# A change to a kernel

A Trainium2 kernel in raw Bass. Each change is traced through the code before it is run; then its result is given, and at the end why.

## The inputs

The reference program's inputs, by name, type and shape:

~~~text
x: float32 [50000, 128]
src: int32 [25000]
dst: int32 [25000]
edge_attr_64: float32 [25000, 64]
edge_weight: float32 [25000]
L0_gnn_W1: float32 [128, 128]
L0_gnn_b1: float32 [128]
L0_gnn_W2: float32 [128, 128]
L0_gnn_b2: float32 [128]
L1_gnn_Wqk: float32 [128, 128]
L1_gnn_bqk: float32 [128]
L1_gnn_Wv: float32 [128, 128]
L1_gnn_bv: float32 [128]
L1_gnn_Wo: float32 [128, 128]
L1_gnn_bo: float32 [128]
L1_gnn_gamma: float32 [128]
L1_gnn_beta: float32 [128]
L2_gnn_We1: float32 [320, 32]
L2_gnn_be1: float32 [32]
L2_gnn_We2: float32 [32, 128]
L2_gnn_be2: float32 [128]
L2_gnn_Wn1: float32 [256, 64]
L2_gnn_bn1: float32 [64]
L2_gnn_Wn2: float32 [64, 128]
L2_gnn_bn2: float32 [128]
L3_gnn_W: float32 [128, 128]
L3_gnn_b: float32 [128]
L3_gnn_gamma: float32 [128]
L3_gnn_beta: float32 [128]
~~~

## The kernel

This version passes the check below. Parts that the changes do not touch are left out, as marked.

~~~python
import math
from contextlib import ExitStack, contextmanager
import concourse.bass as bass
from concourse import mybir
F32 = mybir.dt.float32
BF16 = mybir.dt.bfloat16
F16 = mybir.dt.float16
I32 = mybir.dt.int32
ALU = mybir.AluOpType
ACT = mybir.ActivationFunctionType
AX_X = mybir.AxisListType.X
P = 128
D = 128
# ... lines 14 to 16 left out
G = 4
NT = 200
EP = NT * P
NGE = NT // G
LOW_STEP = 2 * G * P
NHI, LO_BITS, NLO = 98, 9, 512
NN = NHI * NLO
# ... lines 24 to 26 left out
NGN = NN // (P * G)
HW = D + 8
XW = D + HW
COPY = 4096
TW = 132
RW = 260
# ... lines 33 to 46 left out
Z_COLS = Z_VALID + NGE
def pipeline(eng, n, parts, slots=2):
    parts = [(p + (0,))[:3] for p in parts]
    deep = max(lag for _, lag, _ in parts)
    looped = (n - deep) // slots * slots
    def step(k):
        for part, lag, more in parts:
            if 0 <= k - lag < n + more:
                part(k - lag, (k - lag) % slots)
    for k in range(deep):
        step(k)
    with eng.Fori(0, looped - slots + 1, slots) as i:
        for k in range(deep, deep + slots):
            for part, lag, _ in parts:
                part(i + (k - lag), (k - lag) % slots)
    for k in range(deep + looped, max(n + lag + more for _, lag, more in parts)):
        step(k)
# ... lines 64 to 89 left out
def build(nc, t, debug):
    root = ExitStack()
    with root:
        def dram(name, shape):
            return nc.dram_tensor(name, shape, F32, kind="ExternalOutput" if debug else "Internal").ap()
        meta_d = dram("meta_d", (NN, 8))
        sum1_d = dram("sum1_d", (NN + G * P, D))
        x1_d = dram("x1_d", (NX, D))
        n_d = dram("n_d", (NN, XW))
        sum_d = dram("sum_d", (NGE * P, G * P))
        src_d = dram("src_d", (EP,))
# ... lines 101 to 107 stand in the diff
        def sb(name, shape, dt=F32, ctx=root):
            return ctx.enter_context(nc.sbuf_tensor(f"{name}_{stage[0]}", shape, dt))
        def sem(name):
            return nc.alloc_semaphore(f"{name}_{stage[0]}")
        @contextmanager
        def phase():
# ... lines 114 to 128 left out
        table_src = sb("table_src", [P, NT], I32)
# ... lines 130 to 144 left out
        urow = sb("urow", [1, 2 * TW])
# ... lines 146 to 151 left out
        passed = {n: sem("passed_" + n) for n in ("pool", "dve", "act", "pe", "sp")}
        def hold(name, eng, s, value):
            eng.wait_ge(s, value)
            eng.sem_inc(passed[name], 1)
        def rows_of(table, g, width, first=0):
            return table[bass.ds(g * (G * P) + first, G * P), 0:width].rearrange("(j p) f -> p j f", p=P)
# ... lines 158 to 165 left out
        def summing_parts(dve, st, tmp, root, rs, nb, link, mixed, rooted, inverted, scaled):
# ... lines 167 to 197 left out
        def gather(pool, out, table, index, s):
            pool.indirect_dma_start(out=out, out_offset=None, in_=table,
                                    in_offset=bass.IndirectOffsetOnAxis(ap=index, axis=0)).then_inc(s, 16)
# ... lines 201 to 204 left out
        with phase() as c:
# ... lines 206 to 215 left out
            before = sb("before", [NT // 2, 2], I32, c)
# ... lines 217 to 234 left out
            neg, root, rs, nb = (sb(n, [P, 2, G], F32, c) for n in ("neg", "root", "rs", "nb"))
# ... lines 236 to 254 left out
            loads, zeroed, zero_ready, vec, columns_ps, columns_in, weights_ps, act_link, rows_out, x_copied, \
                hot_ready, lows_ready, hot_used, deg_ready, root_ready, totals_ready, offsets_ps, meta_ready, meta_out, \
                groups_ready, cols_ready, cols_ps, set_up, firsts_ready = (sem(n) for n in (
# ... lines 258 to 260 left out
            ms_in = [sem(f"ms_in{s}") for s in range(2)]
            q = [{n: sem(f"c{conv}_{n}") for n in (
# ... lines 263 to 266 left out
            er_in, bc_in, sums_out, sums_back, bcd_in, bcs_in = (
                [[sem(f"c{conv}_{n}{s}") for s in range(2)] for conv in range(2)]
# ... lines 269 to 294 left out
            with nc.Block() as block:
                @block.sync
                def _(sp):
# ... lines 298 to 306 left out
                    for s in range(2):
                        for conv in range(2):
                            sp.sem_inc(sums_out[conv][s], 16)
                    sp.wait_ge(rows_out, 48)
                    def stages(conv):
                        e = q[conv]
                        def load_bc(g, s):
# ... lines 314 to 338 left out
                    sp.wait_ge(zeroed, 16 * (NN // (P * 28) + 1))
# ... lines 340 to 342 left out
                def _(pool):
# ... lines 344 to 350 left out
                    def stages(conv):
# ... lines 352 to 363 left out
                        if conv == 0:
                            pool.wait_ge(zeroed, 16 * (NN // (P * 28) + 1))
                        else:
                            pool.wait_ge(x_copied, 16 * (NX // COPY))
                        def scatter(g, s):
# ... lines 369 to 378 left out
                            pool.sem_inc(e["landed"], 1)
                        pool.sem_inc(e["landed"], 2)
# ... lines 381 to 384 left out
                def _(pe):
# ... lines 386 to 407 left out
                    pe.sem_inc(hot_used, 2)
                    pe.wait_ge(set_up, 1)
# ... lines 410 to 421 left out
                    def stages(conv):
                        e = q[conv]
                        pe.sem_inc(e["sums_ps"], 2)
                        pe.sem_inc(e["he_ps"], 2)
                        pe.sem_inc(e["comb_ps"], 2)
# ... lines 427 to 480 left out
                def _(act):
# ... lines 482 to 495 left out
                    act.dma_start(sum1_d[NN:NN + G * P, :].rearrange("(p r) f -> p (r f)", p=P), zero_rows[:, 0:G * D]).then_inc(
# ... lines 497 to 502 left out
                    act.wait_ge(set_up, 1)
                    def signs(g, s):
                        hold("act", act, hot_used, g + 1)
                        for j in range(G):
                            last = nc.scalar.activation(lows[:, s, 0, j, :], iota[:, :], ACT.Sign,
                                                        bias=split["ls"][:, bass.ds(g * G + j, 1)])
                        last.then_inc(lows_ready, 1)
                    def stages(conv):
                        e = q[conv]
                        act.sem_inc(e["h_ready"], 2)
                        act.sem_inc(e["sums_in"], 2)
                        act.sem_inc(e["he_ready"], 1)
                        act.sem_inc(e["add_ready"], 2)
# ... lines 516 to 563 left out
                def _(dve):
# ... lines 565 to 578 left out
                    nc.vector.tensor_scalar(edge_cols[:, 0, 64:64 + NGE], dstF[:, G:NT + 1:G], last_row, None, ALU.mult).then_inc(
# ... lines 580 to 590 left out
                    dve.sem_inc(groups_ready, 1)
# ... lines 592 to 609 left out
                    dve.sem_inc(set_up, 1)
# ... lines 611 to 624 left out
                    dve.sem_inc(firsts_ready, 1)
# ... lines 626 to 692 left out
                    def stages(conv):
                        e = q[conv]
                        dve.sem_inc(e["mask_ready"], 2)
                        dve.sem_inc(e["reach_ready"], 2)
                        dve.sem_inc(e["combine_ready"], 2)
# ... lines 698 to 712 left out
                        def scales(g, s):
# ... lines 714 to 716 left out
                            nc.vector.tensor_tensor(nb[:, s, :], neg[:, s, :], rs[:, s, :], ALU.mult).then_inc(e["scaled"], 1)
# ... lines 718 to 755 left out
                        if conv == 0:
# ... lines 757 to 759 left out
                            dve.sem_inc(cols_ready, 1)
                            finalize()
                            dve.wait_ge(zeroed, 16 * (NN // (P * 28) + 1))
# ... lines 763 to 765 left out
                        def reached(g, s):
# ... lines 767 to 776 left out
                            if conv == 0:
# ... lines 778 to 784 left out
                                dve.sem_inc(e["combine_ready"], 1)
# ... lines 786 to 817 left out
        with phase() as c:
# ... lines 819 to 824 left out
            root, rs, nb = (sb(n, [P, S8, G], F32, c) for n in ("root", "rs", "nb"))
# ... lines 826 to 829 left out
            sum_link, mixed, rooted, inverted, scaled, summed, set_up, set_link, of_ready, x1_ps, h_ready, tail_ready, row_ready = (sem(f"nd_{n}") for n in (
                    "sum_link", "mixed", "rooted", "inverted", "scaled", "summed", "set_up", "set_link", "of_ready", "x1_ps",
                    "h_ready", "tail_ready", "row_ready"))
            rows_in, stored = ([sem(f"nd_{n}{s}") for s in range(S8)] for n in ("rows_in", "stored"))
            with nc.Block() as block:
                @block.sync
                def _(sp):
                    for s in range(S8):
                        sp.sem_inc(stored[s], 16)
                    def load(g, s):
                        sp.wait_ge(stored[s], (g - s) * 2 + 16)
                        sp.dma_start(T[:, s, :, HW:XW], node_rows_of(x1_d, g, D)).then_inc(rows_in[s], 16)
                        sp.dma_start(mt[:, s, :, :], node_rows_of(meta_d, g, 8)).then_inc(rows_in[s], 16)
                    def store(g, s):
                        hold("sp", sp, row_ready, g + S8 + 1)
                        sp.wait_ge(tail_ready, g + 1)
                        sp.dma_start(node_rows_of(n_d, g, XW), T[:, s, :, :]).then_inc(stored[s], 16)
                    pipeline(sp, NGN, [(load, 0), (store, 5)], S8)
                    for s in range(S8):
                        sp.wait_ge(stored[s], 16 * ((NGN - s + S8 - 1) // S8) + 16)
                @block.vector
                def _(dve):
# ... lines 852 to 855 left out
                    nc.vector.scalar_tensor_tensor(out=last_bias[:, :], in0=he_last[1][:, :], scalar=not_bias[:, :],
                                                   in1=only_bias[:, :], op0=ALU.mult, op1=ALU.add).then_inc(set_up, 1)
                    dve.sem_inc(row_ready, S8)
# ... lines 859 to 869 left out
                    differences, squares, total, inverse, weighting, offset = summing_parts(
                        dve, st, tmp, root, rs, nb, sum_link, mixed, rooted, inverted, scaled)
                    pipeline(dve, NGN, [(stats, 0), (inverse, 1), (rows_summed, 0), (differences, 0), (offset, 1), (squares, 0),
                                        (total, 0), (biased, 2)], S8)
                @block.scalar
                def _(act):
                    act.preload_act_table(ACT.Sqrt)
                    act.wait_ge(set_up, 1)
                    def of(g, s):
                        hold("act", act, row_ready, g + 1)
# ... lines 880 to 884 left out
                    def relus(g, s):
                        act.wait_ge(scaled, g + 1)
                        for j in range(G):
                            last = nc.scalar.activation(T[:, s, j, 0:D], bank[s][:, j * P:(j + 1) * P], ACT.Relu,
                                                        bias=nb[:, s, j:j + 1], scale=rs[:, s, j:j + 1])
                        last.then_inc(h_ready, 1)
                    roots = rooting(act, tmp, root, mixed, rooted)
                    pipeline(act, NGN, [(of, 0), (relus, 2), (roots, 1), (tails, 1)], S8)
                @block.tensor
                def _(pe):
# ... lines 895 to 901 left out
                                                    of_group[0:NGN + 1, s, :], start=False, stop=True, skip_group_check=True)
                        last.then_inc(x1_ps, 1)
                    pipeline(pe, NGN, [(x1, 0)], S8)
        with phase() as c:
            S8 = 8
            xs = sb("xs", [P, S8, G, XW], F32, c)
            xd = sb("xd", [P, S8, G, XW], F32, c)
            hd = xd[:, :, :, 0:D]
            x2 = sb("x2", [P, 4, G, D], F32, c)
            B, late = 2 * G, 5
            nt = sb("nt", [P, 4, B, XW], F32, c)
            bc = sb("bc", [P, 4, G * P], F32, c)
            st = sb("st", [P, S8, B + G, 6], F32, c)
            tmp = sb("tmp", [P, 2, 3, B + G], F32, c)
            root, rs, nb = (sb(n, [P, S8, B + G], F32, c) for n in ("root", "rs", "nb"))
            sum_link, mixed, rooted, inverted = (sem(f"at_{n}") for n in ("sum_link", "mixed", "rooted", "inverted"))
            hdT, attT = (sb(n, [P, 2, G * P], F32, c) for n in ("hdT", "attT"))
            junk = sb("junk", [P, G, D + 1], F32, c)
            score, e, rden = (sb(n, [P, S8, G], F32, c) for n in ("score", "e", "rden"))
            same = sb("same", [P, 4, G, P], F32, c)
            sums = sb("sums", [P, 4, G, TW], F32, c)
            summed2, scaled, indexed, weighted, hdT_ps, hdT_in, r_ps, clip_link, score_ready, \
                e_ready, same_ready, sum_ps, sum_in, set_up, attT_ps, attT_in, o_ps, o_used, rden_ready, row_link, z_ready, \
                x2_link, x2_ready = (sem(f"at_{n}") for n in (
                    "summed2", "scaled", "indexed", "weighted", "hdT_ps", "hdT_in", "r_ps",
                    "clip_link", "score_ready", "e_ready", "same_ready", "sum_ps", "sum_in", "set_up", "attT_ps",
                    "attT_in", "o_ps", "o_used", "rden_ready", "row_link", "z_ready", "x2_link", "x2_ready"))
            rows_in = [sem(f"at_rows_in{s}") for s in range(S8)]
            first_in = [sem(f"at_first_in{s}") for s in range(4)]
            nb_link, n_summed, nz_ready, nx_link, nx_ready = (sem(f"at_{n}") for n in (
                "nb_link", "n_summed", "nz_ready", "nx_link", "nx_ready"))
            n_in, n_stored = ([sem(f"at_{n}{s}") for s in range(4)] for n in ("n_in", "n_stored"))
            bc_in, stored = ([sem(f"at_{n}{s}") for s in range(4)] for n in ("bc_in", "stored"))
            hdT_p, rp, sum_p, attT_p, o_p = bank[0], [bank[1], bank[2]], bank[3], bank[4], [bank[5], bank[6]]
            def count8(g, s, dmas):
                return (g - s) * (2 * dmas) + 16 * dmas
            def count4(g, s):
                return (g - s % 4) * 4 + 16
            def chunk_of(table, g, width):
                return table[bass.ds(g * (B * P), B * P), 0:width].rearrange("(p j) f -> p j f", p=P)
            with nc.Block() as block:
                @block.gpsimd
                def _(pool):
                    pool.wait_ge(set_up, 1)
                    def src_used(g, s):
                        hold("pool", pool, sum_in, g * G + G + 1)
                    def dst_used(g, s):
                        hold("pool", pool, x2_ready, g + 1)
                    def rows(g, s):
                        for j in range(G):
                            edges = g * G + j
                            gather(pool, xs[:, s, j, :], n_d, srcI[:, edges:edges + 1], rows_in[s])
                            gather(pool, xd[:, s, j, :], n_d, dstI[:, edges:edges + 1], rows_in[s])
                    def exps(g, s):
                        hold("pool", pool, score_ready, g + 2)
                        nc.gpsimd.tensor_tensor(e[:, s, :], base[:, :], score[:, s, :], ALU.pow).then_inc(e_ready, 1)
                    unrolled(NGE, [(exps, 3), (src_used, S8), (dst_used, S8), (rows, 0)], S8)
                @block.sync
                def _(sp):
                    def bc_used(g, s):
                        sp.wait_ge(same_ready, g + 1)
                    def load_bc(g, s):
                        sp.dma_start(bc[:, s % 4, :], dst_d[bass.ds(g * (G * P), G * P)].partition_broadcast(P)).then_inc(
                            bc_in[s % 4], 16)
                    def first_used(g, s):
                        hold("sp", sp, sum_in, g * G + G + 1)
                    def load_first(g, s):
                        load_carry(sp, g, s).then_inc(first_in[s % 4], 16)
                    def store(g, s):
                        sp.wait_ge(x2_ready, g + 1)
                        sp.dma_start(rows_of(x2_d, g, D, NN), x2[:, s % 4, :, :]).then_inc(stored[s % 4], 16)
                    def load_nodes(g, s):
                        sp.wait_ge(n_stored[s % 4], count4(g, s))
                        sp.dma_start(nt[:, s % 4, :, :], chunk_of(n_d, g, XW)).then_inc(n_in[s % 4], 16)
                    def store_nodes(g, s):
                        sp.wait_ge(nx_ready, g + 1)
                        sp.dma_start(chunk_of(x2_d, g, D), nt[:, s % 4, :, 0:D]).then_inc(n_stored[s % 4], 16)
                    pipeline(sp, NGE, [(bc_used, 4), (load_bc, 0), (load_nodes, 0, -1), (first_used, 6), (load_first, 2), (store, 8),
                                       (store_nodes, 3, -1)], S8)
                    for s in range(4):
                        sp.wait_ge(n_stored[s], 16 * ((NGE - 1 - s + 3) // 4) + 16)
                        sp.wait_ge(stored[s], 16 * ((NGE - s + 3) // 4) + 16)
                @block.vector
                def _(dve):
                    nc.vector.memset(st[:, :, :, :], 0.0)
                    nc.vector.memset(sums[:, 3, G - 1, :], 0.0).then_inc(sum_in, 1)
                    dve.wait_ge(sum_in, 1)
                    dve.sem_inc(set_up, 1)
                    dve.sem_inc(score_ready, 1)
                    dve.sem_inc(o_used, 2)
                    for s in range(4):
                        dve.sem_inc(stored[s], 16)
                        dve.sem_inc(n_stored[s], 16)
                    def indices(g, s):
                        dve.wait_ge(rows_in[s], count8(g, s, 2 * G))
                        nc.vector.tensor_copy(table_src[:, bass.ds(g * G, G)], xs[:, s, :, D + M_INDEX])
                        nc.vector.tensor_copy(table_dst[:, bass.ds(g * G, G)], xd[:, s, :, D + M_INDEX])
                        nc.vector.tensor_copy(ginv_dst[:, bass.ds(g * G, G)], xd[:, s, :, D + M_GINV])
                        nc.vector.tensor_copy(w_src[:, bass.ds(g * G, G)], xs[:, s, :, D + M_GINV])
                    def scores(g, s):
                        dve.wait_ge(r_ps, g + 1)
                        for j in range(G):
                            last = nc.vector.scalar_tensor_tensor(
                                out=junk[:, j, :], in0=rp[j // 2][:, (j % 2) * TW:(j % 2) * TW + D + 1], scalar=float(D) ** -0.5,
                                in1=xs[:, s, j, 0:D + 1], op0=ALU.mult, op1=ALU.mult, accum_out=score[:, s, j:j + 1])
# ... lines 1007 to 1009 left out
                    def sames(g, s):
                        dve.wait_ge(bc_in[s % 4], count4(g, s))
                        equal_rows(same[:, s % 4, :, :], bc[:, s % 4, :], g).then_inc(same_ready, 1)
# ... lines 1013 to 1035 left out
                    def added(g, s):
                        dve.wait_ge(stored[s % 4], count4(g, s))
# ... lines 1038 to 1041 left out
                    differences, squares, total, inverse, weighting, offset = summing_parts(
                        dve, st, tmp, root, rs, nb, sum_link, mixed, rooted, inverted, scaled)
                    def nodes_biased(g, s):
                        dve.wait_ge(n_in[s % 4], count4(g, s))
# ... lines 1046 to 1062 left out
                    pipeline(dve, NGE, [(nodes_biased, 1, -1), (denominator, 6), (inverse, 2, late), (attended, 6), (offset, 2, late),
# ... lines 1064 to 1068 left out
                def _(act):
                    act.preload_act_table(ACT.Sqrt)
                    act.wait_ge(set_up, 1)
# ... lines 1072 to 1080 left out
                    def total(j):
                        def part(g, s):
                            act.wait_ge(sum_ps, g * G + j + 1)
                            nc.scalar.activation(sums[:, s % 4, j, 0:D + 1], sum_p[:, 0:D + 1], ACT.Copy).then_inc(sum_in, 1)
# ... lines 1085 to 1088 left out
                    def normed(g, s):
                        act.wait_ge(scaled, g + late + 1)
                        at = (s + late) % S8
                        for j in range(G):
                            last = nc.scalar.activation(hd[:, s, j, :], hd[:, s, j, :], ACT.Identity,
                                                        bias=nb[:, at, B + j:B + j + 1],
# ... lines 1095 to 1097 left out
                    def nodes_normed(half):
                        def part(g, s):
                            act.wait_ge(scaled, g + 1)
                            for j in range(half * G, half * G + G):
                                last = nc.scalar.activation(nt[:, s % 4, j, 0:D], nt[:, s % 4, j, 0:D], ACT.Identity,
                                                            bias=nb[:, s, j:j + 1], scale=rs[:, s, j:j + 1])
# ... lines 1104 to 1109 left out
                def _(pe):
                    pe.wait_ge(set_up, 1)
# ... lines 1112 to 1124 left out
                    def total(j):
                        def part(g, s):
                            if j == 0:
                                pe.wait_ge(same_ready, g + 1)
                                pe.wait_ge(first_in[s % 4], count4(g, s))
# ... lines 1130 to 1148 left out
                    pipeline(pe, NGE, [(total(0), 4), (product, 2), (total(1), 4), (attended, 5), (total(2), 4),
                                       (transposes, 1), (total(3), 4), (output, 5)], S8)
        with phase() as c:
# ... lines 1152 to 1155 left out
            xs, hs, sums = (sb(n, [P, 4, G, D], F32, c) for n in ("xs", "hs", "sums"))
# ... lines 1157 to 1161 left out
            root, rs, nb = (sb(n, [P, S8, norms], F32, c) for n in ("root", "rs", "nb"))
            sum_link, mixed, rooted, inverted = (sem(f"mlp_{n}") for n in ("sum_link", "mixed", "rooted", "inverted"))
# ... lines 1164 to 1168 left out
            same = sb("same", [P, 2, G, P], F32, c)
            x3 = sb("x3", [P, 4, G, D], F32, c)
            nx = sb("nx", [P, 4, B, D], F32, c)
            nv = sb("nv", [P, 4, B, TW], F32, c)
            nm = sb("nm", [P, 4, B, 8], F32, c)
            nd_ready = sem("mlp_nd_ready")
            n_summed, n_summed3, nh_ready, nx_ready, tails_ready, nv_ready = (sem(f"mlp_{n}") for n in (
                "n_summed", "n_summed3", "nh_ready", "nx_ready", "tails_ready", "nv_ready"))
            n_in, nx_stored, nv_stored = ([sem(f"mlp_{n}{s}") for s in range(4)] for n in ("n_in", "nx_stored", "nv_stored"))
            summed, scaled, h_ready, hT_ps, hsT_in, hdT_in, hid_ps, hid_in, msg_ps, msg_in, \
                nhid_ps, nhid_in, nmsg_ps, nmsg_in, same_ready, sum_ps, sum_in, set_up, r_link, x3_ready = (
                    sem(f"mlp_{n}") for n in (
                        "summed", "scaled", "h_ready", "hT_ps", "hsT_in", "hdT_in",
                        "hid_ps", "hid_in", "msg_ps", "msg_in", "nhid_ps", "nhid_in", "nmsg_ps", "nmsg_in", "same_ready",
                        "sum_ps", "sum_in", "set_up", "r_link", "x3_ready"))
            tail_link, weighted = sem("mlp_tail_link"), sem("mlp_weighted")
            rows_in = [sem(f"mlp_rows_in{s}") for s in range(S8)]
            ef_in, bc_in, stored = ([sem(f"mlp_{n}{s}") for s in range(4)] for n in ("ef_in", "bc_in", "stored"))
            first_in = [sem(f"mlp_first_in{s}") for s in range(4)]
            hs_p, hd_p, hid_p, msg_p, nhid_p, nmsg_p, sum_p = bank[0], bank[1], bank[2], bank[3], bank[4], bank[5], bank[6]
            def count4(g, s, dmas=1):
                return (g - s % 4) * (4 * dmas) + 16 * dmas
            def chunk_of(table, g, first, width):
                return table[bass.ds(g * (B * P), B * P), first:first + width].rearrange("(p j) f -> p j f", p=P)
            def count8(g, s, dmas):
                return (g - s) * (2 * dmas) + 16 * dmas
            with nc.Block() as block:
                @block.gpsimd
                def _(pool):
                    pool.wait_ge(set_up, 1)
                    def src_used(g, s):
                        hold("pool", pool, h_ready, g + 1)
                    def dst_used(g, s):
                        hold("pool", pool, x3_ready, g + 1)
                    def rows(g, s):
                        for j in range(G):
                            edges = g * G + j
                            gather(pool, xs[:, s % 4, j, :], x2_d, table_src[:, edges:edges + 1], rows_in[s])
                            gather(pool, xd[:, s, j, :], x2_d, table_dst[:, edges:edges + 1], rows_in[s])
                    unrolled(NGE, [(src_used, 4), (dst_used, S8), (rows, 0)], S8)
                @block.sync
                def _(sp):
# ... lines 1211 to 1214 left out
                    def bc_used(g, s):
                        sp.wait_ge(same_ready, g + 1)
                    def load_bc(g, s):
                        sp.dma_start(bc[:, s % 4, :], dst_d[bass.ds(g * (G * P), G * P)].partition_broadcast(P)).then_inc(
                            bc_in[s % 4], 16)
                    def first_used(g, s):
                        hold("sp", sp, sum_in, g * G + G + 1)
                    def load_first(g, s):
# ... lines 1223 to 1237 stand in the diff
                        sp.dma_start(chunk_of(r_d, g, D, TW), nv[:, s % 4, :, :]).then_inc(nv_stored[s % 4], 16)
                        sp.dma_start(chunk_of(v_d, g, 0, TW), nv[:, s % 4, :, :]).then_inc(nv_stored[s % 4], 16)
                    pipeline(sp, NGE, [(load_nodes, 0, -1), (ef_used, 5), (load_ef, 1), (bc_used, 6), (load_bc, 2), (first_used, 8), (load_first, 4),
# ... lines 1241 to 1247 stand in the diff
                    nc.vector.memset(nhid[64:65, :, :], 1.0)
                    nc.vector.memset(nv[:, :, :, D + 2:TW], 0.0)
                    nc.vector.tensor_copy(own_tail[:, :, 1], seg_end[:, :])
                    nc.vector.tensor_tensor(w_src[:, :], w_src[:, :], ew[:, :], ALU.mult)
                    nc.vector.tensor_tensor(rg_dst[:, :], ginv_dst[:, :], seg_end[:, :], ALU.mult).then_inc(tail_link, 1)
                    dve.wait_ge(tail_link, 1)
                    nc.vector.tensor_tensor(own_tail[:, :, 0], rg_dst[:, :], ginv_dst[:, :], ALU.mult).then_inc(tail_link, 1)
                    dve.wait_ge(tail_link, 2)
                    nc.vector.memset(st[:, :, :, :], 0.0)
                    nc.vector.memset(sums[:, 3, G - 1, :], 0.0).then_inc(sum_in, 1)
                    dve.wait_ge(sum_in, 1)
                    dve.sem_inc(set_up, 1)
# ... lines 1260 to 1266 stand in the diff
                        for j in range(G):
                            nc.vector.bn_stats(st[:, s, j, :], xs[:, s % 4, j, :])
                        for j in range(G):
                            last = nc.vector.bn_stats(st[:, s, G + j, :], xd[:, s, j, :])
                        last.then_inc(summed, 1)
# ... lines 1272 to 1274 left out
                    def sames(g, s):
                        dve.wait_ge(bc_in[s % 4], count4(g, s))
                        equal_rows(same[:, s % 2, :, :], bc[:, s % 4, :], g).then_inc(same_ready, 1)
                    def own(g, s):
                        dve.wait_ge(stored[s % 4], count4(g, s))
                        nc.vector.tensor_tensor(x3[:, s % 4, :, :], xd[:, s, :, :], hd[:, s, :, :], ALU.add).then_inc(r_link, 1)
                    def with_sums(g, s):
                        dve.wait_ge(r_link, g + 1)
                        dve.wait_ge(sum_in, g * G + G + 1)
                        nc.vector.tensor_tensor(x3[:, s % 4, :, :], x3[:, s % 4, :, :], sums[:, s % 4, :, :], ALU.add).then_inc(x3_ready, 1)
                    def nodes_stats(g, s):
                        dve.wait_ge(n_in[s % 4], count4(g, s, 2))
                        for j in range(B):
                            last = nc.vector.bn_stats(st[:, s, 2 * G + j, :], nx[:, s % 4, j, :])
                        last.then_inc(n_summed, 1)
                    def nodes_h2(g, s):
                        dve.wait_ge(scaled, g + 1)
                        dve.wait_ge(nv_stored[s % 4], count4(g, s, 2))
                        for j in range(BD):
                            last = nc.vector.tensor_scalar(nv[:, s % 4, j, 0:D], nx[:, s % 4, j, :], rs[:, s, 2 * G + j:2 * G + j + 1],
                                                           nb[:, s, 2 * G + j:2 * G + j + 1], ALU.mult, ALU.add)
                        last.then_inc(nd_ready, 1)
                    def nodes_added(g, s):
                        dve.wait_ge(nd_ready, g + 1)
                        dve.wait_ge(nh_ready, g + 1)
                        nc.vector.scalar_tensor_tensor(out=nx[:, s % 4, :, :], in0=nv[:, s % 4, :, 0:D], scalar=0.0, in1=nx[:, s % 4, :, :],
                                                       op0=ALU.max, op1=ALU.add).then_inc(nx_ready, 1)
                    def tails(g, s):
                        dve.wait_ge(nv_stored[s % 4], count4(g, s, 2))
                        nc.vector.tensor_copy(nv[:, s % 4, :, D:D + 2], nm[:, s % 4, :, M_Q:M_BARE + 1]).then_inc(tails_ready, 1)
                    def nodes_stats3(g, s):
                        dve.wait_ge(nx_ready, g + 1)
                        for j in range(B):
                            last = nc.vector.bn_stats(st[:, (s + late) % S8, C3 + j, :], nx[:, s % 4, j, :])
# ... lines 1309 to 1315 left out
                    differences, squares, total, inverse, weighting, offset = summing_parts(
                        dve, st, tmp, root, rs, nb, sum_link, mixed, rooted, inverted, scaled)
# ... lines 1318 to 1320 left out
                    pipeline(dve, NGE, [(inverse, 2), (hdT_copy, 4), (weigh, 2 + late, -1), (own, 7), (weighed, 2 + late, -1),
# ... lines 1322 to 1325 left out
                def _(act):
                    act.preload_act_table(ACT.Sqrt)
                    act.wait_ge(set_up, 1)
                    def relus(g, s):
                        act.wait_ge(scaled, g + 1)
                        for k, x, h in ((0, xs[:, s % 4, :, :], hs[:, s % 4, :, :]), (G, xd[:, s, :, :], hd[:, s, :, :])):
                            for j in range(G):
                                last = nc.scalar.activation(h[:, j, :], x[:, j, :], ACT.Relu, bias=nb[:, s, k + j:k + j + 1],
# ... lines 1334 to 1338 left out
                    def hidden(g, s):
                        act.wait_ge(hid_ps, g + 1)
                        nc.scalar.activation(hid[:, s % 2, :], hid_p[0:32, :], ACT.Relu, bias=C["be1"][0:32, :]).then_inc(hid_in, 1)
                    def message(g, s):
                        act.wait_ge(msg_ps, g + 1)
                        nc.scalar.activation(msg[:, s % 2, :], msg_p[:, :], ACT.Relu, bias=C["be2"][:, :]).then_inc(msg_in, 1)
                    def nhidden(g, s):
                        act.wait_ge(nhid_ps, g + 1)
                        nc.scalar.activation(nhid[0:64, s % 2, :], nhid_p[0:64, :], ACT.Relu, bias=C["bn1"][0:64, :]).then_inc(nhid_in, 1)
                    def nmessage(g, s):
                        act.wait_ge(nmsg_ps, g + 1)
                        nc.scalar.activation(nmsg[:, s % 2, :, :].rearrange("p j f -> p (j f)"), nmsg_p[:, :],
                                             ACT.Relu).then_inc(nmsg_in, 1)
                    def total(j):
                        def part(g, s):
                            act.wait_ge(sum_ps, g * G + j + 1)
                            nc.scalar.activation(sums[:, s % 4, j, :], sum_p[:, 0:D], ACT.Copy).then_inc(sum_in, 1)
                        return part
                    def nodes_h2(g, s):
                        act.wait_ge(scaled, g + 1)
                        act.wait_ge(nv_stored[s % 4], count4(g, s, 2))
                        for j in range(BD, B):
                            last = nc.scalar.activation(nv[:, s % 4, j, 0:D], nx[:, s % 4, j, :], ACT.Identity,
                                                        bias=nb[:, s, 2 * G + j:2 * G + j + 1], scale=rs[:, s, 2 * G + j:2 * G + j + 1])
                        last.then_inc(nh_ready, 1)
                    def nodes_v(g, s):
# ... lines 1365 to 1367 left out
                        for j in range(B):
                            last = nc.scalar.activation(nv[:, s % 4, j, 0:D], nx[:, s % 4, j, :], ACT.Relu,
                                                        bias=nb[:, at, C3 + j:C3 + j + 1], scale=rs[:, at, C3 + j:C3 + j + 1])
                        last.then_inc(nv_ready, 1)
                    roots = rooting(act, tmp, root, mixed, rooted)
                    pipeline(act, NGE, [(hsT_copy, 4), (total(0), 6), (nodes_h2, 2, -1), (nhidden, 5), (total(1), 6), (hidden, 4),
# ... lines 1374 to 1376 left out
                def _(pe):
                    pe.wait_ge(set_up, 1)
# ... lines 1379 to 1384 left out
                    def hidden(g, s):
# ... lines 1386 to 1389 left out
                        hold("pe", pe, ef_in[s % 4], count4(g, s))
# ... lines 1391 to 1406 left out
                    def total(j):
                        def part(g, s):
                            if j == 0:
                                pe.wait_ge(same_ready, g + 1)
                                pe.wait_ge(first_in[s % 4], count4(g, s))
                                pe.wait_ge(nmsg_in, g + 1)
                            before = sums[:, s % 4, j - 1, :] if j else sums[:, (s - 1) % 4, G - 1, :]
                            pe.wait_ge(sum_in, g * G + j + 1)
                            nc.tensor.matmul(sum_p[:, 0:D], same[:, s % 2, j, :], nmsg[:, s % 2, j, :], start=True, stop=False)
                            nc.tensor.matmul(sum_p[:, 0:D], carry[:, s % 4, j, :], before, start=False, stop=True).then_inc(sum_ps, 1)
                        return part
                    pipeline(pe, NGE, [(total(0), 6), (nhidden, 5), (total(1), 6), (hidden, 4), (total(2), 6),
# ... lines 1419 to 1426 stand in the diff
            nv_in = [sem(f"gc_nv_in{s}") for s in range(4)]
            st = sb("st", [P, S8, 2 * G, 6], F32, c)
            tmp = sb("tmp", [P, 2, 3, 2 * G], F32, c)
            root, rs, nb = (sb(n, [P, S8, 2 * G], F32, c) for n in ("root", "rs", "nb"))
            bc = sb("bc", [P, 4, G * P], F32, c)
            same = sb("same", [P, 4, G, P], F32, c)
            sums = sb("sums", [P, 4, G, TW], F32, c)
            slot_free, set_up, summed, sum_link, mixed, rooted, inverted, weighted, scaled, tails_ready, h_ready, same_ready, sum_ps, sum_in, \
                v_ready, gram_done, gram_zero = (
                sem(f"gc_{n}") for n in (
                    "slot_free", "set_up", "summed", "sum_link", "mixed", "rooted", "inverted", "weighted", "scaled", "tails_ready",
                    "h_ready", "same_ready", "sum_ps", "sum_in", "v_ready", "gram_done", "gram_zero"))
            src_in, dst_in, scattered = ([sem(f"gc_{n}{s}") for s in range(S8)] for n in ("src_in", "dst_in", "scattered"))
            bc_in = [sem(f"gc_bc_in{s}") for s in range(4)]
            first_in = [sem(f"gc_first_in{s}") for s in range(4)]
            sum_p = bank[4]
            def count8(g, s, dmas):
                return (g - s) * (2 * dmas) + 16 * dmas
            def count4(g, s):
                return (g - s % 4) * 4 + 16
            with nc.Block() as block:
                @block.gpsimd
                def _(pool):
                    pool.wait_ge(set_up, 1)
                    def written(g, s):
                        hold("pool", pool, scattered[s], count8(g, s, G))
                        hold("pool", pool, gram_done, g + 1)
                    def rows(g, s):
# ... lines 1455 to 1461 stand in the diff
                            edges = g * G + j
                            pool.indirect_dma_start(out=r_d, out_offset=bass.IndirectOffsetOnAxis(ap=out_row[:, edges:edges + 1], axis=0),
                                                    in_=rd[:, s, j, :], in_offset=None).then_inc(scattered[s], 16)
                    unrolled(NGE, [(written, S8), (rows, 0), (scatter, 6)], S8)
                @block.sync
# ... lines 1467 to 1473 stand in the diff
                        sp.dma_start(bc[:, s % 4, :], dst_d[bass.ds(g * (G * P), G * P)].partition_broadcast(P)).then_inc(
                            bc_in[s % 4], 16)
                    def first_used(g, s):
                        hold("sp", sp, sum_in, g * G + G + 1)
                    def load_first(g, s):
                        load_carry(sp, g, s).then_inc(first_in[s % 4], 16)
                    def load_nodes(g, s):
                        sp.wait_ge(nodes_done, g + 1)
                        sp.dma_start(nv[:, s % 4, :, :], v_d[bass.ds(g * (B * P), B * P), :].rearrange("(p j) f -> p j f", p=P)).then_inc(
                            nv_in[s % 4], 16)
                    pipeline(sp, NGE, [(bc_used, 4), (load_bc, 0), (first_used, 4), (load_first, 0), (load, 0), (load_nodes, 0, -1)], S8)
# ... lines 1485 to 1491 stand in the diff
                    dve.wait_ge(sum_in, 1)
                    dve.sem_inc(set_up, 1)
                    dve.sem_inc(nodes_done, 4)
                    def stats(g, s):
                        dve.wait_ge(src_in[s], count8(g, s, G))
                        dve.wait_ge(dst_in[s], count8(g, s, 1))
                        for j in range(G):
                            nc.vector.bn_stats(st[:, s, j, :], xs[:, s, j, 0:D])
                        for j in range(G):
                            last = nc.vector.bn_stats(st[:, s, G + j, :], rd[:, s, j, 0:D])
# ... lines 1502 to 1504 left out
                    differences, squares, total, inverse, weighting, offset = summing_parts(
                        dve, st, tmp, root, rs, nb, sum_link, mixed, rooted, inverted, scaled)
# ... lines 1507 to 1509 left out
                    def tails(g, s):
                        nc.vector.tensor_copy(rd[:, s, :, V_SUM:V_COUNT + 1], own_tail[:, bass.ds(g * G, G), :]).then_inc(tails_ready, 1)
                    def sames(g, s):
                        dve.wait_ge(bc_in[s % 4], (g - s % 4) * 4 + 16)
                        for j in range(G):
                            to = bc[:, s % 4, j * P:(j + 1) * P]
                            last = nc.vector.tensor_scalar(same[:, s % 4, j, :], to, dstF[:, bass.ds(g * G + (j + 1), 1)],
                                                           w_src[:, bass.ds(g * G + j, 1)], ALU.is_equal, ALU.mult)
                        last.then_inc(same_ready, 1)
                    def own(g, s):
                        dve.wait_ge(tails_ready, g + 1)
                        dve.wait_ge(sum_in, g * G + G + 1)
                        for j in range(G):
                            last = nc.vector.scalar_tensor_tensor(
                                out=rd[:, s, j, D:2 * D + 1], in0=sums[:, s % 4, j, 0:D + 1], scalar=rg_dst[:, bass.ds(g * G + j, 1)],
                                in1=rd[:, s, j, D:2 * D + 1], op0=ALU.mult, op1=ALU.add)
                        last.then_inc(v_ready, 1)
                    pipeline(dve, NGE, [(inverse, 2), (weigh, 2), (own, 5), (weighed, 2), (offset, 2), (stats, 1), (sames, 2), (rows_summed, 1),
                                        (differences, 1), (tails, 2), (squares, 1), (total, 1)], S8)
                    dve.wait_ge(gram_done, NGE)
# ... lines 1530 to 1532 left out
                def _(act):
                    act.preload_act_table(ACT.Sqrt)
                    act.wait_ge(set_up, 1)
                    def total(j):
                        def part(g, s):
                            act.wait_ge(sum_ps, g * G + j + 1)
                            nc.scalar.activation(sums[:, s % 4, j, 0:D + 1], sum_p[:, 0:D + 1], ACT.Copy).then_inc(sum_in, 1)
                        return part
# ... lines 1541 to 1547 stand in the diff
                                                        scale=rs[:, s, G + j:G + j + 1])
                        last.then_inc(h_ready, 1)
                    roots = rooting(act, tmp, root, mixed, rooted)
                    pipeline(act, NGE, [(total(0), 3), (total(1), 3), (relus, 2), (total(2), 3), (total(3), 3), (roots, 1)], S8)
                @block.tensor
                def _(pe):
# ... lines 1554 to 1557 left out
                                     skip_group_check=True)
                    def total(j):
                        def part(g, s):
                            if j == 0:
                                pe.wait_ge(same_ready, g + 1)
                                pe.wait_ge(h_ready, g + 1)
# ... lines 1564 to 1570 stand in the diff
                    def moments(j):
                        def part(g, s):
                            if j == 0:
                                pe.wait_ge(v_ready, g + 1)
                            v = rd[:, s, j, D:V_COUNT + 1]
                            nc.tensor.matmul(bank[7][:, 0:D + 2], v[:, 0:D], v, start=False, stop=False, skip_group_check=True)
# ... lines 1577 to 1581 left out
                    def node_moments(j):
                        def part(g, s):
                            if j == 0:
                                pe.wait_ge(nv_in[s % 4], count4(g, s))
# ... lines 1586 to 1591 left out
                    pipeline(pe, NGE, [p for j in range(G) for p in ((total(j), 3), (moments(j), 7), (node_moments(j), 2, -1))], S8)
# ... lines 1593 to 1595 left out
        with phase() as c:
# ... lines 1597 to 1599 left out
            rows_ps, rows_ready, y_ps, z_ready, e_ps, link, var_ready, pow_done = (sem(f"bn_{n}") for n in ("rows_ps", "rows_ready", "y_ps", "z_ready", "e_ps", "link", "var_ready", "pow_done"))
# ... lines 1601 to 1644 left out
        with phase() as c:
# ... lines 1646 to 1649 left out
            wT_ps, wT_in, y_ps, y_used, link2, y_ready = (sem(f"out_{n}") for n in (
                "wT_ps", "wT_in", "y_ps", "y_used", "link2", "y_ready"))
            rows_in = [sem(f"out_rows_in{s}") for s in range(S8)]
            stored = [sem(f"out_stored{s}") for s in range(S8)]
            with nc.Block() as block:
                @block.sync
                def _(sp):
                    for s in range(S8):
                        sp.sem_inc(stored[s], 16)
                    def load(g, s):
                        sp.wait_ge(stored[s], (g - s) * 2 + 16)
                        sp.dma_start(r[:, s, :, :], node_rows_of(r_d, g, RW)).then_inc(rows_in[s], 16)
# ... lines 1662 to 1678 left out
                def _(act):
# ... lines 1680 to 1683 left out
                    def store(g, s):
                        act.wait_ge(y_ready, g + 1)
                        act.dma_start(node_rows_of(t["out"], g, D), y[:, s, :, :]).then_inc(stored[s], 16)
                    pipeline(act, NGN, [(to_sbuf, 0), (store, 2)], S8)
                    for s in range(S8):
                        act.wait_ge(stored[s], 16 * ((NGN - s + S8 - 1) // S8) + 16)
                @block.vector
                def _(dve):
                    dve.sem_inc(y_used, 2)
# ... lines 1693 to 1753 left out
~~~

## The check

Each version is built for the chip and then run in the instruction-level simulator with its race detector on. The run must end, and the outputs must be finite and agree with the reference within bounds. A version can fail by a data race, a semaphore race, a deadlock, NaN or inf, wrong values, a read of memory that it has not written, or a refusal by the build. The simulator fills memory that was never written with NaN and refuses most reads of bytes that still belong to an earlier tile.

## Change 1, to the kernel above

~~~diff
--- before.py
+++ after.py
@@ -101,7 +101,6 @@
         dst_d = dram("dst_d", (EP,))
         first_d = dram("first_d", (EP,))
         x2_d = dram("x2_d", (NN + EP, D))
-        x3_d = dram("x3_d", (NN + EP, D))
         v_d = dram("v_d", (NN, TW))
         r_d = dram("r_d", (NN + EP, RW))
         stage = [0]
@@ -1223,15 +1222,14 @@
                         load_carry(sp, g, s).then_inc(first_in[s % 4], 16)
                     def store(g, s):
                         sp.wait_ge(x3_ready, g + 1)
-                        sp.dma_start(rows_of(x3_d, g, D, NN), x3[:, s % 4, :, :]).then_inc(stored[s % 4], 16)
+                        sp.dma_start(rows_of(r_d, g, D, NN), x3[:, s % 4, :, :]).then_inc(stored[s % 4], 16)
                     def load_nodes(g, s):
                         hold("sp", sp, nv_ready, g + 1)
-                        hold("sp", sp, nx_stored[s % 4], count4(g, s, 2))
+                        hold("sp", sp, nx_stored[s % 4], count4(g, s))
                         sp.dma_start(nx[:, s % 4, :, :], chunk_of(x2_d, g, 0, D)).then_inc(n_in[s % 4], 16)
                         sp.dma_start(nm[:, s % 4, :, :], chunk_of(meta_d, g, 0, 8)).then_inc(n_in[s % 4], 16)
                     def store_x3(g, s):
                         sp.wait_ge(nx_ready, g + 1)
-                        sp.dma_start(chunk_of(x3_d, g, 0, D), nx[:, s % 4, :, :]).then_inc(nx_stored[s % 4], 16)
                         sp.dma_start(chunk_of(r_d, g, 0, D), nx[:, s % 4, :, :]).then_inc(nx_stored[s % 4], 16)
                     def store_v(g, s):
                         sp.wait_ge(nv_ready, g + 5)
@@ -1241,7 +1239,7 @@
                                        (store_x3, 3, -1), (store_v, 4, -1), (store, 8)], S8)
                     for s in range(4):
                         sp.wait_ge(stored[s], 16 * ((NGE - s + 3) // 4) + 16)
-                        sp.wait_ge(nx_stored[s], 32 * ((NGE - 1 - s + 3) // 4) + 32)
+                        sp.wait_ge(nx_stored[s], 16 * ((NGE - 1 - s + 3) // 4) + 16)
                         sp.wait_ge(nv_stored[s], 32 * ((NGE - 1 - s + 3) // 4) + 32)
                 @block.vector
                 def _(dve):
@@ -1260,7 +1258,7 @@
                     dve.sem_inc(nv_ready, 4)
                     for s in range(4):
                         dve.sem_inc(stored[s], 16)
-                        dve.sem_inc(nx_stored[s], 32)
+                        dve.sem_inc(nx_stored[s], 16)
                         dve.sem_inc(nv_stored[s], 32)
                     def stats(g, s):
                         dve.wait_ge(rows_in[s], count8(g, s, 2 * G))
@@ -1419,8 +1417,9 @@
                                        (nmessage, 5), (message, 4), (total(3), 6), (transposes, 3)], S8)
         with phase() as c:
             S8 = 8
-            xs = sb("xs", [P, S8, G, TW], F32, c)
+            xs = sb("xs", [P, S8, G, RW], F32, c)
             rd = sb("rd", [P, S8, G, RW], F32, c)
+            h = sb("h", [P, 4, G, TW], F32, c)
             B = 2 * G
             nv = sb("nv", [P, 4, B, TW], F32, c)
             nodes_done = sem("gc_nodes_done")
@@ -1455,7 +1454,7 @@
                         pool.sem_inc(slot_free, 1)
                         for j in range(G):
                             edges = g * G + j
-                            gather(pool, xs[:, s, j, 0:D], x3_d, table_src[:, edges:edges + 1], src_in[s])
+                            gather(pool, xs[:, s, j, :], r_d, table_src[:, edges:edges + 1], src_in[s])
                     def scatter(g, s):
                         hold("pool", pool, v_ready, g + 1)
                         for j in range(G):
@@ -1467,7 +1466,7 @@
                 def _(sp):
                     def load(g, s):
                         sp.wait_ge(slot_free, g + 1)
-                        sp.dma_start(rd[:, s, :, 0:D], rows_of(x3_d, g, D, NN)).then_inc(dst_in[s], 16)
+                        sp.dma_start(rd[:, s, :, 0:D], rows_of(r_d, g, D, NN)).then_inc(dst_in[s], 16)
                     def bc_used(g, s):
                         sp.wait_ge(same_ready, g + 1)
                     def load_bc(g, s):
@@ -1485,7 +1484,7 @@
                 @block.vector
                 def _(dve):
                     nc.vector.memset(bank[7][:, :], 0.0)
-                    nc.vector.memset(xs[:, :, :, D:TW], 1.0)
+                    nc.vector.memset(h[:, :, :, D:TW], 1.0)
                     nc.vector.memset(rd[:, :, :, V_COUNT + 1:RW], 0.0)
                     nc.vector.memset(bank[1][:, :], 0.0).then_inc(gram_zero, 1)
                     nc.vector.memset(sums[:, 3, G - 1, :], 0.0).then_inc(sum_in, 1)
@@ -1541,7 +1540,7 @@
                     def relus(g, s):
                         act.wait_ge(scaled, g + 1)
                         for j in range(G):
-                            nc.scalar.activation(xs[:, s, j, 0:D], xs[:, s, j, 0:D], ACT.Relu, bias=nb[:, s, j:j + 1],
+                            nc.scalar.activation(h[:, s % 4, j, 0:D], xs[:, s, j, 0:D], ACT.Relu, bias=nb[:, s, j:j + 1],
                                                  scale=rs[:, s, j:j + 1])
                         for j in range(G):
                             last = nc.scalar.activation(rd[:, s, j, D:2 * D], rd[:, s, j, 0:D], ACT.Relu, bias=nb[:, s, G + j:G + j + 1],
@@ -1564,7 +1563,7 @@
                                 pe.wait_ge(first_in[s % 4], count4(g, s))
                             before = sums[:, s % 4, j - 1, 0:D + 1] if j else sums[:, (s - 1) % 4, G - 1, 0:D + 1]
                             pe.wait_ge(sum_in, g * G + j + 1)
-                            nc.tensor.matmul(sum_p[:, 0:D + 1], same[:, s % 4, j, :], xs[:, s, j, 0:D + 1], start=True, stop=False)
+                            nc.tensor.matmul(sum_p[:, 0:D + 1], same[:, s % 4, j, :], h[:, s % 4, j, 0:D + 1], start=True, stop=False)
                             nc.tensor.matmul(sum_p[:, 0:D + 1], carry[:, s % 4, j, :], before, start=False,
                                              stop=True).then_inc(sum_ps, 1)
                         return part
~~~

### Trace

1. The hunks in order:
 - DRAM: `x3_d` is removed.
 - MLP sync: edge rows x3 now go to `r_d` rows NN.., columns 0:128. `nx_stored` counts one DMA per trip instead of two, and `store_x3` keeps only its `r_d` store.
 - MLP end wait and vector seed: `nx_stored` uses 16 in place of 32.
 - Last edge phase: `xs` widens from 132 to 260 columns, and `h` [P,4,G,132] is new.
 - Pool gather: it takes whole rows of `r_d` into `xs[:, s, j, :]`.
 - Sync `load`: reads `r_d` at NN, columns 0:128.
 - Vector: the memset of ones moves from `xs` to `h`.
 - `relus` writes `h` at s % 4, and the matmul reads `h`.

2. Semaphore `nx_stored`. NGE = 200/4 = 50, and node trips are g = 0..48. The seed is 16. `count4(g, s)` gives 16 at g=0, 32 at g=4, and (48-0)*4+16 = 208 at g=48, slot 0. Before trip 48, slot 0 has stored g=0..44, which is 12 stores, so 16+192 = 208. The end wait is 16*(52//4)+16 = 224 for slot 0, which is 13 stores plus the seed. For slot 3 it is 16*(49//4)+16 = 208: g=3..47, 12 stores. Each wait needs the full total with one outstanding DMA per slot, so the counts agree.

3. Does anything still use `x3_d`? The diff replaces its two stores, the gather and the load. No other printed line names it.

4. SBUF space. `xs` grows by 8*4*128*4 = 16384 bytes and `h` adds 4*4*132*4 = 8448. The printed large tiles then are 33280 (`xs`), 33280 (`rd`), 8448, 16896 (`nv`), 8192 (`bc`), 8192 (`same`) and 8448 (`sums`), about 117 KB. The attention phase already holds two of 33792, `nt` at 33792, and more than 40000 besides. The new phase stays below that one.

5. `h` has four slots where `xs` had eight. Could `relus(g+4)` overwrite `h` while PE reads trip g? On the scalar queue, step k runs `total(j)` for k-3 and `relus` for k-2. `relus(4)` runs at step 6, and `total(3)` of trip 0 ran at step 3 after `act.wait_ge(sum_ps, 4)`. That increment sits on the last matmul of trip 0, and the Trainium skill (TensorE) states that matmuls complete in program order. Middle trip: `relus(24)` at step 26 follows the wait for trip 20 at step 23. PE reads after `pe.wait_ge(h_ready, g + 1)`. Column 128 of `h` is written by the vector memset before `sum_in` and `set_up`. Four slots suffice.

6. `xs` reuse. Gather g+8 follows `gram_done` and `scattered[s]` for trip g. The readers are `bn_stats` and the first four activations of `relus`. `h_ready` is incremented on a later activation, and the scalar queue is FIFO; `own`, moments and scatter come downstream. Without the in-place write, fewer accesses touch `xs`. That closes.

7. Who orders accesses to `r_d` in the last edge phase? `scatter` at lag 6 writes `r_d` rows `out_row`, while `rows` at lag 0 gathers `r_d` rows `table_src` and `load` reads rows NN+512g and up. At step 8, gather 8 is issued while scatters 0..2 may be in flight. DMAs on one queue are not ordered in completion, as the Trainium skill (DMA) warns. Safety rests on disjoint rows. `table_src` comes from M_INDEX and addresses the row with a node's final value; the last edge's row or an untouched node's row would fit. `out_row` would need to send last edges to node rows and other edges to their own rows. Its construction is left out, as is that of M_INDEX. For `load`, an own-row scatter of trip g follows `dst_in`, `stats`, `scaled` and `v_ready`, so it is ordered. The hazard stays possible but is not shown.

8. Which bytes does the wide gather read? `gather(pool, xs[:, s, j, :], r_d, ...)` needs 260 columns per row. For node rows, columns 0:128 come from `store_x3` and columns 128:260 from `store_v`, the latter with its tail memset. Both stores are waited for at the end of the MLP phase. For edge rows NN+e, `rows_of(r_d, g, D, NN)` writes only columns 0:128.

9. Who writes columns 128:260 of an edge row before the gather? The only printed writer is the scatter of the same later phase, at lag 6. On trip 0 no scatter has run. `table_src` is filled from node metadata and was used against `x2_d`, a table of NN + EP rows whose edge part holds updated values. So any source that is also a destination is expected to point at a row ≥ NN. For such a row, 132 floats are memory never written, where the old gather read 128 written columns of `x3_d`.

10. Do the unwritten columns matter to the values? `stats` reads `xs[..., 0:D]` and `relus` reads 0:D. The matmul reads `h`, whose column 128 is 1.0. Nothing consumes `xs` columns 128:260, so values cannot be poisoned; only the DMA read itself can offend. The code elsewhere initialises tails that stores carry: `memset(nv[:, :, :, D + 2:TW], 0.0)` and `memset(rd[:, :, :, V_COUNT + 1:RW], 0.0)`. That treatment fits a check on bytes that a DMA reads. An initialisation of `r_d` among left-out lines is not shown.

11. Weighing. Counts, slots, space and `h` ordering close. Two places remain: the gather of never-written columns of `r_d` edge rows, met on the first trips whatever the schedule, and the same-phase gather against scatter on `r_d`, which depends on unseen indices. The first ranks higher. The forecast is a refused read of unwritten DRAM, with real room for a pass because those columns are never used.

Verdict before the run: it reads memory that it has not written, or goes out of bounds (chance of passing: 38 in 100).

### Result

The version produced NaN or inf.

~~~text
NonfiniteError: r_d has 6336 nan elements, 19.038461538461537% of the runs that the gather moves
~~~

## Trying a fix

Steps 8 and 9 found this fault. A gather moves 128 rows of 260 columns, 33280 elements; 6336 is 48 × 132, or 19.04%: likely 48 rows at NN or above, each lacking columns 128:260 of `r_d`. The MLP `store` has to supply finite tails.

~~~diff
--- before.py
+++ after.py
@@ -1167,5 +1167,6 @@
             nmsg = sb("nmsg", [P, 2, G, D], F32, c)
             same = sb("same", [P, 2, G, P], F32, c)
-            x3 = sb("x3", [P, 4, G, D], F32, c)
+            x3_rows = sb("x3", [P, 4, G, RW], F32, c)
+            x3 = x3_rows[:, :, :, 0:D]
             nx = sb("nx", [P, 4, B, D], F32, c)
             nv = sb("nv", [P, 4, B, TW], F32, c)
@@ -1223,5 +1224,5 @@
                     def store(g, s):
                         sp.wait_ge(x3_ready, g + 1)
-                        sp.dma_start(rows_of(r_d, g, D, NN), x3[:, s % 4, :, :]).then_inc(stored[s % 4], 16)
+                        sp.dma_start(rows_of(r_d, g, RW, NN), x3_rows[:, s % 4, :, :]).then_inc(stored[s % 4], 16)
                     def load_nodes(g, s):
                         hold("sp", sp, nv_ready, g + 1)
@@ -1246,4 +1247,5 @@
                     nc.vector.memset(nhid[64:65, :, :], 1.0)
                     nc.vector.memset(nv[:, :, :, D + 2:TW], 0.0)
+                    nc.vector.memset(x3_rows[:, :, :, D:RW], 0.0)
                     nc.vector.tensor_copy(own_tail[:, :, 1], seg_end[:, :])
                     nc.vector.tensor_tensor(w_src[:, :], w_src[:, :], ew[:, :], ALU.mult)
~~~

Fifty stores of 512 rows now write all EP edge rows at full width, and the zeros precede `x3_ready` on the vector queue. Semaphore counts stay. The MLP phase grows by 4*4*132*4 = 8448 bytes per partition, which likely fits. The main risk is the second place of step 7: gathers and scatters share `r_d` without a wait, and their row indices come from left-out lines. Disjoint rows would let it pass. Chance of passing: 68 in 100.

The patched version passed the check.

The run confirms that finite tails in edge rows end the report of NaN; the patched version was not run on a chip. The outputs rest on the same values as before, so only the check is quieted. The price is 8448 bytes per partition and wider stores. "The MLP `store` has to supply" is too strong: the first phase, whose `zero_rows` clears `sum1_d`, is another place. "Without a wait" overlooks `written`, which waits for older scatters.

## Why change 1 failed

The deciding rule comes from the message and the check: unwritten memory is NaN, and a gather's source runs are tested for it, whether or not a later line uses the bytes. Before the change the gather took 128 fully written columns of `x3_d`. `bn_stats` and `relus` read `xs` columns 0:D, and the matmul reads `h`, so by the code these bytes would do no harm on a chip (not run).

The trace in hindsight. The fault was reached: steps 8 and 9 decided it. Step 11 worded it as "a refused read of unwritten DRAM"; the check instead reported NaN elements in `r_d`.

Step 7 is false in "scatters 0..2 may be in flight" when gather 8 is issued. `written` waits for `scattered[0]` at `count8(0, 0, G)` = 64, so trip 0's four scatters have landed, and by the listed order scatter 2 is issued after gather 8.

Step 9 rested on how `M_INDEX` is built, which is left out; the NaN rows support it. Step 7's gather-against-scatter doubt stays in the patched version, whose run reported no race. The doubt in steps 10 and 11 whether the check looks at carried bytes is settled: it does.

To carry over. When a gather is widened or moved to another table, list for every class of row the index can name (node rows, edge rows) which columns are written before the gather that reads them. This check tests them even where nothing later reads the extra columns.
